# Graph network: three edge-attention layers, then one linear edge-sum layer

A Trainium2 kernel in raw Bass, and a series of changes to it. Each change is traced through the code, then its result is given.

Each layer walks the sorted edges in 98 turns of 16 edges per partition, with two buffer sets chosen by `k`. In a turn the Pool queue gathers most source rows by indirect DMA, while the PE fetches the remaining `GE` blocks with one-hot matmuls into `pG`, accumulating three bf16 parts of each fp32 value. The Vector engine picks the wanted row out of each product in `select_rows`, the Activation engine copies it to `xl` in `rows_copied`, and the Vector engine runs the segmented scans. The fourth pass adds edge features from the PE in place of attention. Engines are ordered by counting semaphores such as `s_pg`, `s_sel`, `s_rows` and `s_used`, whose wait values are computed from layer, pair and `k`.

## The inputs

The reference program's inputs, by name, type and shape:

~~~text
x: float32 [6250, 64]
src: int32 [200000]
dst: int32 [200000]
edge_attr_16: float32 [200000, 16]
L0_gnn_Wl1: float32 [64, 64]
L0_gnn_Wr1: float32 [64, 64]
L0_gnn_a1: float32 [4, 16]
L0_gnn_b1: float32 [64]
L0_gnn_Wl2: float32 [64, 64]
L0_gnn_Wr2: float32 [64, 64]
L0_gnn_a2: float32 [4, 16]
L0_gnn_b2: float32 [64]
L0_gnn_Wl3: float32 [64, 64]
L0_gnn_Wr3: float32 [64, 64]
L0_gnn_a3: float32 [4, 16]
L0_gnn_b3: float32 [64]
L1_gnn_W_edge: float32 [64, 16]
L1_gnn_b_edge: float32 [64]
L1_gnn_W1: float32 [64, 64]
L1_gnn_b1: float32 [64]
L1_gnn_gamma: float32 [64]
L1_gnn_beta: float32 [64]
L1_gnn_W2: float32 [64, 64]
L1_gnn_b2: float32 [64]
~~~

## The kernel

This version passes the check below. Parts that the changes do not touch are left out, as marked.

~~~python
from contextlib import ExitStack
import numpy as np
import concourse.bass as bass
from concourse import mybir
ALU = mybir.AluOpType
ACT = mybir.ActivationFunctionType
AX = mybir.AxisListType
F32 = mybir.dt.float32
BF16 = mybir.dt.bfloat16
I16 = mybir.dt.int16
I32 = mybir.dt.int32
P = 128
N, C, H, O = 6250, 64, 4, 16
E, KE = 200000, 16
LAYERS = 3
G = 16
J = 1568
TURNS = J // G
PAIRS = TURNS // 2
SHARES = ((0, 2), (2, 3))
GE = SHARES[-1][1]
GD = G - GE
GEL = (3, 3)
EP = P * J
B = 49
NB = P * B
GB = 7
GROUPS = B // GB
EC = GE * P
ROUND = 1.5 * 2.0 ** 23
G1 = G + 1
HO = O + 1
HALF = HO // 2 + 1
V = H * HO
TW = C + H
WW = TW + C
ROW = V + H
SR = 196
SROWS = EP // SR
ZERO_ROW = EP
NEG = -1.0e38
EPS = 1e-5
SLOPE = 0.2
LAST_PAD = N - (P - 1) * B
def build(nc, t):
    with ExitStack() as ctx:
        def sb(name, shape, dt=F32):
            return ctx.enter_context(nc.sbuf_tensor("sb_" + name, shape, dt))
        def sem(name):
            return ctx.enter_context(nc.semaphore(name))
        def two(name):
            return [sem(f"{name}{k}") for k in range(2)]
        xl_table = nc.dram_tensor("xl_table", (NB, TW), F32, kind="Internal").ap()
        xr_table = nc.dram_tensor("xr_table", (NB, C), F32, kind="Internal").ap()
        marks = nc.dram_tensor("marks", (EP + NB, C), F32, kind="Internal").ap()
        state_rows = nc.dram_tensor("state_rows", (EP + 1 + P, ROW), F32, kind="Internal").ap()
        agg_rows = nc.dram_tensor("agg_rows", (EP + 1 + P, C), F32, kind="Internal").ap()
        splitters = nc.dram_tensor("splitters", (SROWS,), I32, kind="Internal").ap()
        ranks = nc.dram_tensor("ranks", (1 + NB,), I32, kind="Internal").ap()
        codes = nc.dram_tensor("codes", (TURNS, EC), I16, kind="Internal").ap()
        hots = nc.dram_tensor("hots", (TURNS, P, GB * EC), BF16, kind="Internal").ap()
# ... lines 62 to 66 left out
        XL = sb("XL", [P, B, TW])
        XR = sb("XR", [P, B, C])
# ... lines 69 to 152 left out
        pe_code = lr[0:TURNS].rearrange("p g c -> p (g c)")[:, 0:EC // 2].bitcast(I16)
        pe_src_r = lr[:].rearrange("p g c -> p (g c)")[:, EC:EC + TURNS * GE].bitcast(I32)
        src_r_flat = src_r[:, 0, :]
        v_turn = v_in[:, :, 1:G1]
        v_heads = v_turn[:, 0:C, :].rearrange("p (o h) g -> p g h o", h=H)
        v_denom = v_turn[:, C:V, :]
        v_lin = v_in[:, 0:C, :]
        lin_run = s_run[:, 0:C, :]
        zT = wide[0:C, 0:NB]
        uT = wide[0:C, NB:2 * NB]
        pG = ctx.enter_context(nc.psum_tensor("pG", [P, 4, 512], F32))
        pT, pP = pG[:, 0:2, :], pG[:, 2:4, :]
        pB = ctx.enter_context(nc.psum_tensor("pB", [P, 2048], F32))
        xr = pB[:, 0:C * G].rearrange("p (c g) -> p c g", g=G)
        at = C * G
        f_flat = pB[:, at:at + HALF * H * G1]
        f_half = f_flat.rearrange("p (o h g) -> p o h g", h=H, g=G1)
        at += HALF * H * G1
        w_turn = pB[:, at:at + H * G].rearrange("p (h g) -> p h g", h=H)
        a_turn = pB[:, at + H * G:at + H * G + C]
        pE = pB[:, 0:1024]
        same_half = pB[:, C * G:C * G + C // 2 * G1]
        hT = xl[0:C, 0].rearrange("p g c -> p (g c)")[:, 0:GB * P].rearrange("p (i q) -> p i q", i=GB)
        bn = sb("bn", [C, 10])
        group_sum = sb("group_sum", [C, GROUPS + 1])
# ... lines 178 to 222 left out
        def chain(eng, signal, base=0):
            count = [0]
            def done(ins):
                count[0] += 1
                ins.then_inc(signal, 1)
            def last():
                eng.wait_ge(signal, base + count[0])
            return done, last, count
        K_TURN, K_ENDS, K_NODE = 5, 11, 4 * GROUPS
        block = ctx.enter_context(nc.Block())
        @block.sync
        def _(sp):
# ... lines 235 to 248 left out
            sp.dma_start(w_gat[:, :, 0:C], t["w_left"]).then_inc(s_weights, 16)
            sp.dma_start(w_gat[:, :, TW:WW], t["w_right"]).then_inc(s_weights, 16)
            sp.dma_start(a_all[:, :], t["a_rows"].partition_broadcast(P)).then_inc(s_weights, 16)
            sp.dma_start(b_all[:, :], t["b_rows"].partition_broadcast(P)).then_inc(s_weights, 16)
# ... lines 253 to 276 left out
            def load_mark(turn, k):
                sp.dma_start(mark[:, k].rearrange("p g c -> p (g c)"),
                             marks_runs[:, bass.ds(turn * (G * C), G * C)]).then_inc(s_mark[k], 16)
            def load_attr(turn, k):
                sp.dma_start(attr[:, k, :], t["attr_t"][bass.ds(turn, 1)].rearrange("a p q -> (a p) q")).then_inc(s_attr[k], 16)
            def load_idx(turn, k):
                sp.dma_start(idx[:, k, :], t["src_edges"][:, bass.ds(turn * G, G)]).then_inc(s_idx[k], 16)
            def load_hot(turn, k):
                sp.dma_start(one_hot[k].rearrange("p m e -> p (m e)"),
                             hots[bass.ds(turn, 1)].rearrange("a p e -> (a p) e")).then_inc(s_hot_in[k], 16)
            def attention_loads(turn_all, use, ahead, k, fresh, last):
                if not last:
                    sp.wait_ge(s_xr, turn_all + 1)
                    load_mark(ahead, k)
                sp.wait_ge(s_xl[k], (use + 1) * (16 * GD))
                load_idx(ahead, k)
                if fresh and not last:
                    sp.wait_ge(s_hot[k], use + 2)
                    sp.dma_start(hots[bass.ds(ahead, 1)].rearrange("a p e -> (a p) e"),
                                 one_hot[k].rearrange("p m e -> p (m e)")).then_inc(s_hot_out[k], 16)
                else:
                    sp.wait_ge(s_pg[1], turn_all + 1)
                    load_hot(ahead, k)
            def load_code(turn, k):
                sp.dma_start(code[k], codes[bass.ds(turn, 1), :].rearrange("a e -> (a e)").partition_broadcast(P)
                             ).then_inc(s_code[k], 16)
            def tables_out(l):
                for g in range(GROUPS):
                    sl = slice(g * GB, (g + 1) * GB)
                    sp.wait_ge(s_xlxr, l * GROUPS + (g + 1))
                    sp.dma_start(xl_table.rearrange("(p b) c -> p b c", p=P)[:, sl, :], XL[:, sl, :]).then_inc(s_tab_l, 16)
                    sp.dma_start(xr_table.rearrange("(p b) c -> p b c", p=P)[:, sl, :], XR[:, sl, :]).then_inc(s_tab_r, 16)
                sp.wait_ge(s_marked, (l + 1) * (16 * B))
                sp.sem_inc(s_passed, 1)
                for k in range(2):
                    sp.dma_start(mark[:, k].rearrange("p g c -> p (g c)"),
                                 marks_runs[:, k * (G * C):(k + 1) * (G * C)]).then_inc(s_mark[k], 16)
# ... lines 314 to 320 left out
            for k in range(2):
                sp.wait_ge(s_hot_out[k], 16 * PAIRS)
                attention_loads(TURNS - 2 + k, PAIRS - 1, k, k, True, True)
            with sp.Fori(1, LAYERS) as l:
                tables_out(l)
# ... lines 326 to 328 left out
                for k in range(2):
                    attention_loads(l * TURNS + (TURNS - 2 + k), l * PAIRS + (PAIRS - 1), k, k, False, True)
            sp.wait_ge(s_gin, 2)
            sp.dma_start(xl_table.rearrange("(p b) c -> p (b c)", p=P), XL[:].rearrange("p b c -> p (b c)")).then_inc(s_tab_l, 16)
            for k in range(2):
                sp.dma_start(attr[:, k, :], t["attr_t"][k]).then_inc(s_attr[k], 16)
            with sp.Fori(0, PAIRS - 1) as i:
                for k in range(2):
                    sp.wait_ge(s_xl[k], (i + 1) * (16 * (G - GEL[k])) + LAYERS * PAIRS * 16 * GD)
                    load_idx(2 * i + (2 + k), k)
                    sp.wait_ge(s_pg[0], 2 * i + (LAYERS * TURNS + k + 1))
                    sp.sem_inc(s_passed, 1)
                    sp.wait_ge(s_pg[1], 2 * i + (LAYERS * TURNS + k + 1))
                    load_hot(2 * i + (2 + k), k)
                    sp.wait_ge(s_ea[k], i + 1)
                    load_attr(2 * i + (2 + k), k)
            result = t["out"].rearrange("(p b) c -> p b c", p=P)
            for g in range(GROUPS):
                sl = slice(g * GB, (g + 1) * GB)
                sp.wait_ge(s_final, g + 1)
                sp.dma_start(result[:, sl, :], XR[:, sl, :]).then_inc(s_result, 16)
            sp.wait_ge(s_result, 16 * GROUPS)
        @block.gpsimd
        def _(pool):
            def gather(dst, table, index):
                return pool.indirect_dma_start(out=dst, out_offset=None, in_=table,
                                               in_offset=bass.IndirectOffsetOnAxis(ap=index, axis=0))
            def scatter(table, index, src):
                return pool.indirect_dma_start(out=table, out_offset=bass.IndirectOffsetOnAxis(ap=index, axis=0),
                                               in_=src, in_offset=None)
            for g in range(GROUPS):
                pool.wait_ge(s_srow, g + 1)
# ... lines 361 to 363 left out
            pool.wait_ge(s_index, 1)
            def turn_gathers(use, k, blocks):
                pool.wait_ge(s_used[k], use)
                pool.wait_ge(s_idx[k], (use + 1) * 16)
                pool.sem_inc(s_passed, 1)
                for j in blocks:
                    gather(xl[:, k, j, :], xl_table, idx[:, k, j:j + 1]).then_inc(s_xl[k], 16)
            with pool.Fori(0, LAYERS) as l:
                for g in range(GROUPS):
# ... lines 373 to 408 left out
        def place(psum, i):
            return psum[:, i // 4, (i % 4) * P:(i % 4 + 1) * P]
        def product_place(i):
            return pG[:, 2 + i // 3, (i % 3) * WW:(i % 3 + 1) * WW] if i < 6 else pB[:, 0:WW]
        @block.tensor
        def _(pe):
            pe.wait_ge(s_const, 64)
            pe.wait_ge(s_contT, 1)
            pe.transpose(pT[:, 0, 0:P], cont_in[:, 0, :], ident[:, :])
            pe.transpose(pT[:, 0, P:2 * P], cont_in[:, 1, :], ident[:, :]).then_inc(s_contT, 1)
            pe.wait_ge(s_weights, 16 * 9)
            pe.wait_ge(s_contT, 3)
            def pe_gather(copied, q, k):
                pe.wait_ge(s_rows[q], copied)
                pe.sem_inc(s_passed, 1)
                for a in range(*SHARES[q]):
                    for m in range(GB):
                        for part in range(3):
                            product = pe.matmul(pG[:, a, 0:GB * TW], one_hot[k][:, m, a * P:(a + 1) * P],
                                                xl_part[part][:, m * GB * TW:(m + 1) * GB * TW],
                                                start=(m == 0 and part == 0), stop=(m == GB - 1 and part == 2))
                product.then_inc(s_pg[q], 1)
            def attention_layer(l, first):
                for g in range(GROUPS):
                    pe.wait_ge(s_h, l * GROUPS + (g + 1))
# ... lines 434 to 441 left out
                    for i in range(GB):
                        product = pe.matmul(product_place(i), hT[:, i, :], w_gat[:, bass.ds(l, 1), :].rearrange("c a w -> c (a w)"),
                                            start=True, stop=True)
                    product.then_inc(s_pp, 1)
                pe.wait_ge(s_parts, (l + 1) * GROUPS)
                pe.sem_inc(s_passed, 1)
                with pe.Fori(0, PAIRS) as i:
                    for k in range(2):
                        if first:
                            pe.wait_ge(s_hot[k], i + 1)
                        else:
                            pe.wait_ge(s_hot_in[k], (l * PAIRS + i) * 16 - (PAIRS - 1) * 16)
                        pe.sem_inc(s_passed, 1)
                        for q in range(len(SHARES)):
                            pe_gather(l * TURNS + 2 * i + k, q, k)
                pe.wait_ge(s_fin, l + 1)
                pe.sem_inc(s_passed, 1)
                pe.transpose(pT[0:V, 0, 0:P], fin_s[:, :], ident[:, :])
                pe.transpose(pT[0:V, 0, P:2 * P], fin_m[:].rearrange("p o h -> p (o h)"), ident[:, :]).then_inc(s_finT, 1)
                pe.wait_ge(s_rsc, l + 1)
                pe.sem_inc(s_passed, 1)
                pe.transpose(pP[:, 0, 0:V], rs[0:V, 0:P], ident[0:V, 0:V])
                pe.transpose(pP[:, 0, P:P + V], rm[0:V, 0:P], ident[0:V, 0:V]).then_inc(s_rback, 1)
            attention_layer(0, True)
            with pe.Fori(1, LAYERS) as l:
                attention_layer(l, False)
            pe.wait_ge(s_wblk, 16 * 8)
            pe.wait_ge(s_parts, (LAYERS + 1) * GROUPS)
            pe.sem_inc(s_passed, 1)
            with pe.Fori(0, PAIRS) as i:
                for k in range(2):
                    pe.wait_ge(s_hot_in[k], i * 16 + ((LAYERS - 1) * PAIRS + 1) * 16)
                    pe.sem_inc(s_passed, 1)
                    pe_gather(2 * i + (LAYERS * TURNS + k), 0, k)
                    if GEL[k] > 2:
                        pe_gather(2 * i + (LAYERS * TURNS + k), 1, k)
                    pe.wait_ge(s_attr[k], (i + 1) * 16)
                    pe.wait_ge(s_ea_used, 2 * i + k)
                    pe.sem_inc(s_passed, 1)
                    for q in range(2):
                        product = pe.matmul(pE[:, q * 512:(q + 1) * 512], attr[:, k, q * P:(q + 1) * P], w_blk[:, :],
                                        start=True, stop=True)
                    product.then_inc(s_ea[k], 1)
            pe.wait_ge(s_fin, LAYERS + 1)
            pe.transpose(pT[0:C, 0, 0:P], fin_s[:, 0:C], ident[:, :]).then_inc(s_finT, 1)
# ... lines 487 to 502 left out
            for g in range(GROUPS):
# ... lines 504 to 506 left out
                for i in range(GB):
                    b = g * GB + i
                    product = pe.matmul(pT[:, i // 4, (i % 4) * P:(i % 4) * P + C], zT[:, b * P:(b + 1) * P], w2t[:, :],
                                        start=True, stop=True)
                product.then_inc(s_o, 1)
        @block.scalar
        def _(act):
            def copy(out, in_):
                return act.activation(out, in_, ACT.Copy)
            act.wait_ge(s_zero, 1)
# ... lines 517 to 519 left out
                act.dma_start(table[ZERO_ROW:ZERO_ROW + 1, :], zeros[0:1, 0:width]).then_inc(s_filled, 16)
                act.dma_start(table[ZERO_ROW + 1:ZERO_ROW + 1 + P, :], zeros[:, 0:width]).then_inc(s_filled, 16)
            with act.Fori(0, J * C // (B * C)) as i:
                act.dma_start(marks_runs[:, bass.ds(i * (B * C), B * C)], zeros[:, 0:B * C]).then_inc(s_filled, 16)
            act.wait_ge(s_std, 1)
            act.activation(stat[:, 2, :], stat[:, 1, :], ACT.Sqrt).then_inc(s_std, 1)
            def rows_copied(selected, used, q, k):
                act.wait_ge(s_sel[q], selected)
                act.wait_ge(s_used[k], used)
                lo, hi = SHARES[q]
                copy(xl[:, k, GD + lo:GD + hi, :], pG[:, lo:hi, 0:TW]).then_inc(s_rows[q], 1)
            def turn_masks(turn, k):
                copy(pick_turn[:, k], pick[:, :, bass.ds(turn * GE, GE)]).then_inc(s_mask, 1)
            def spread_same(scanned, turn):
                act.wait_ge(s_xr, scanned)
                copy(same_c[:, :, 1:G], same[:, bass.ds(turn, 1), 2:G1].to_broadcast([P, C, G - 1])).then_inc(s_same, 1)
            def spread_neg(turn):
                copy(neg_h[:, :, :], neg[:, bass.ds(turn, 1), :].to_broadcast([P, H, G1])).then_inc(s_e_carried, 1)
            def turn_marks(marked, k):
                act.wait_ge(s_mark[k], marked)
                copy(xr[:, :, 1:G], mark[:, k, 1:G, :].rearrange("p g c -> p c g")).then_inc(s_xrin, 1)
            def hand_out(all_done, stored, turn, k, attention):
                act.wait_ge(s_sums, all_done)
                act.wait_ge(s_stored[k], stored)
                rows = turn_out[:, k].rearrange("p g r -> p (g r)")
                if attention:
                    copy(turn_out[:, k, :, V:ROW], m_run[:, k, :, 1:G1].rearrange("p h g -> p g h"))
                    copy(turn_out[:, k, :, 0:V], s_run[:, :, 1:G1].rearrange("p v g -> p g v")).then_inc(s_out, 1)
                    target = state_runs[:, bass.ds(turn * (G * ROW), G * ROW)]
                else:
                    rows = rows[:, 0:G * C]
                    copy(rows.rearrange("p (g c) -> p g c", g=G), lin_run[:, :, 1:G1].rearrange("p c g -> p g c")).then_inc(s_out, 1)
                    target = agg_runs[:, bass.ds(turn * (G * C), G * C)]
                act.wait_ge(s_out, all_done)
                act.dma_start(target, rows).then_inc(s_stored[k], 16)
            def attention_turn(l, i, k, first=False, last=False):
                use = l * PAIRS + i
                turn = 2 * i + k
                turn_all = l * TURNS + 2 * i + k
                if not last:
                    spread_same(turn_all + 1, turn + 1)
                rows_copied(turn_all + 1, use, 1, k)
                if not first:
                    hand_out(turn_all, (use + k - 1) * 16, turn - 1, 1 - k, True)
                if not last:
                    act.wait_ge(s_added, turn_all + 1)
                    copy(xr_carry[:, :].unsqueeze(2), xr[:, :, G - 1:G]).then_inc(s_xr_carried, 1)
                if not first:
                    copy(v_in[:, :, 0:1], s_run[:, :, G:G1]).then_inc(s_v_carried, 1)
                if not last:
                    act.wait_ge(s_xr_carried, l * (TURNS - 1) + turn + 1)
                    act.sem_inc(s_passed, 1)
                    turn_marks((use + k + 1) * 16, 1 - k)
                act.wait_ge(s_sums, turn_all)
                act.wait_ge(s_args, turn_all + 1)
                act.activation(w_turn, wf_arg[:, 0], ACT.Exp)
                act.activation(f_half[:, :, :, 1:G1], wf_arg[:, 1].unsqueeze(1).to_broadcast([P, HALF, H, G]), ACT.Exp).then_inc(s_w, 1)
                act.activation(v_denom, wf_arg[:, 0], ACT.Exp).then_inc(s_f, 1)
                if not last:
                    copy(e_in[:, 0, :, 0:1], m_run[:, k, :, G:G1])
                    spread_neg(turn + 1)
                    turn_masks(turn + 1, 1 - k)
                    rows_copied(turn_all + 2, use + k, 0, 1 - k)
            def attention_layer(l):
                for g in range(GROUPS):
                    act.wait_ge(s_hT, l * GROUPS + (g + 1))
                    copy(hT[:, 0:4, :], pT[0:C, 0, :].rearrange("p (i q) -> p i q", i=4))
                    copy(hT[:, 4:GB, :], pT[0:C, 1, 0:3 * P].rearrange("p (i q) -> p i q", i=3)).then_inc(s_hTc, 1)
                    act.wait_ge(s_pp, l * GROUPS + (g + 1))
                    for lo, both in ((0, pG[:, 2, 0:3 * WW]), (3, pG[:, 3, 0:3 * WW]), (6, pB[:, 0:WW])):
# ... lines 590 to 606 left out
                attention_turn(l, PAIRS - 1, 0)
                attention_turn(l, PAIRS - 1, 1, last=True)
                hand_out((l + 1) * TURNS, (l + 1) * (16 * PAIRS) - 16, TURNS - 1, 1, True)
                act.wait_ge(s_rarg, l + 1)
                act.activation(rf[0:V, :], ra[0:V, 0, :], ACT.Exp)
# ... lines 612 to 614 left out
            with act.Fori(0, LAYERS) as l:
                attention_layer(l)
            act.wait_ge(s_std, 3)
            act.activation(stat[:, 2, :], stat[:, 1, :], ACT.Sqrt).then_inc(s_std, 1)
            def linear_turn(i, k, first=False):
                use = i + LAYERS * PAIRS
                turn = 2 * i + k
                turn_all = 2 * i + (k + LAYERS * TURNS)
                act.wait_ge(s_sel[0], turn_all)
                act.wait_ge(s_sel[1], turn_all)
                turn_masks(turn, k)
                rows_copied(turn_all + 1, use, 0, k)
                if GEL[k] > 2:
                    rows_copied(turn_all + 1, use, 1, k)
                act.wait_ge(s_sums, turn_all)
                copy(same_half.rearrange("p (c g) -> p c g", g=G1), same[:, bass.ds(turn, 1), :].to_broadcast([P, C // 2, G1]))
                copy(v_lin[:, :, 0:1], lin_run[:, :, G:G1]).then_inc(s_same, 1)
                act.wait_ge(s_lin, turn + 1)
                act.activation(v_lin[:, :, 1:G1], s[:].rearrange("p g c -> p c g"), ACT.Relu).then_inc(s_lin_relu, 1)
                if not first:
                    hand_out(turn_all, (use + k - 1) * 16, turn - 1, 1 - k, False)
            act.wait_ge(s_gin, 4)
            linear_turn(0, 0, first=True)
            linear_turn(0, 1)
            with act.Fori(1, PAIRS) as i:
# ... lines 640 to 642 left out
            for g in range(GROUPS):
                act.wait_ge(s_zT, g + 1)
                copy(zT[:, g * GB * P:(g * GB + 4) * P], pT[0:C, 0, :])
                copy(zT[:, (g * GB + 4) * P:(g + 1) * GB * P], pT[0:C, 1, 0:3 * P]).then_inc(s_zTc, 1)
                act.wait_ge(s_u, g + 1)
                for half, (lo, n) in enumerate(((0, 4), (4, 3))):
# ... lines 649 to 662 left out
        def _(dve):
            tt, ts, cp, red = dve.tensor_tensor, dve.tensor_scalar, dve.tensor_copy, dve.tensor_reduce
            def over(ap, n):
                return ap.unsqueeze(len(ap.shape)).to_broadcast(list(ap.shape) + [n])
            def blocks(ap, n):
                return ap.unsqueeze(1).to_broadcast([P, n] + list(ap.shape[1:]))
            done, last, steps = chain(dve, s_pro)
            def layernorm(dst, src, std_before, done, last):
                done(red(stat[:, 0, :], src, AX.X, ALU.add)); last()
                done(ts(stat[:, 0, :], stat[:, 0, :], 1.0 / C, None, ALU.mult)); last()
                centred = XL[:, :, 0:C]
                done(tt(centred, src, over(stat[:, 0, :], C), ALU.subtract)); last()
                done(tt(dst, centred, centred, ALU.mult)); last()
                done(red(stat[:, 1, :], dst, AX.X, ALU.add)); last()
                ts(stat[:, 1, :], stat[:, 1, :], 1.0 / C, EPS, ALU.mult, ALU.add).then_inc(s_std, 1)
                dve.wait_ge(s_std, std_before + 2)
                done(dve.reciprocal(stat[:, 3, :], stat[:, 2, :])); last()
                return dve.scalar_tensor_tensor(out=dst, in0=centred, scalar=0.0, in1=over(stat[:, 3, :], C),
                                                op0=ALU.max, op1=ALU.mult)
# ... lines 682 to 725 left out
            for n_i, tmp, out in ((pe_src, pe_tmp, pe_code), (pe_src_r, src_r_flat, src_r_flat)):
                done(ts(tmp, n_i, 1.0 / GB, -3.0 / GB, ALU.mult, ALU.add)); last()
                done(ts(tmp, tmp, ROUND, None, ALU.add)); last()
                if out is pe_code:
                    ts(out, tmp, -ROUND, None, ALU.add).then_inc(s_code_cut, 1)
                else:
                    done(ts(tmp, tmp, -ROUND, -float(GB), ALU.add, ALU.mult)); last()
# ... lines 733 to 768 left out
            done(ts(last_edge[:, :], ranks_f[:, 0, :], -1.0, None, ALU.add)); last()
            done(ts(ranks_f[:, 3, :], node_no[:, :], float(EP), None, ALU.add)); last()
            done(tt(ranks_f[:, 3, :], ranks_f[:, 3, :], ranks_f[:, 1, :], ALU.subtract)); last()
            done(tt(ranks_f[:, 3, :], ranks_f[:, 3, :], ranks_f[:, 2, :], ALU.mult)); last()
# ... lines 773 to 776 left out
            def build_one_hot(built, k):
                dve.wait_ge(s_code[k], (built + 1) * 16)
                dve.wait_ge(s_hot_out[k], built * 16)
                dve.sem_inc(s_passed, 1)
                for m in range(GB):
                    ins = ts(one_hot[k][:, m, :], code[k], code_no[:, m:m + 1], None, ALU.is_equal)
                ins.then_inc(s_hot[k], 1)
            def select_rows(gathered, masked, selects, k, q):
                dve.wait_ge(s_mask, masked)
                dve.sem_inc(s_passed, 1)
                dve.wait_ge(s_pg[q], gathered)
                dve.sem_inc(s_passed, 1)
                lo, hi = SHARES[q]
                mask = [pick_turn[:, k, stage, lo:hi] for stage in range(3)]
                rows = pG[:, lo:hi, :]
                dve.copy_predicated(rows[:, :, 0:3 * TW], over(mask[0], 3 * TW), rows[:, :, 4 * TW:7 * TW]).then_inc(s_pick, 1)
                dve.wait_ge(s_pick, selects * 2 + 1)
                dve.sem_inc(s_passed, 1)
                dve.copy_predicated(rows[:, :, 0:2 * TW], over(mask[1], 2 * TW), rows[:, :, 2 * TW:4 * TW]).then_inc(s_pick, 1)
                dve.wait_ge(s_pick, selects * 2 + 2)
                dve.sem_inc(s_passed, 1)
                dve.copy_predicated(rows[:, :, 0:TW], over(mask[2], TW), rows[:, :, TW:2 * TW]).then_inc(s_sel[q], 1)
            def cut_parts(g, base):
                done, last, steps = chain(dve, s_part_steps, base + g * 4)
                src = XL[:, g * GB:(g + 1) * GB, :].rearrange("p b c -> p (b c)")
                sl = slice(g * GB * TW, (g + 1) * GB * TW)
                done(cp(xl_part[0][:, sl], src)); last()
                done(tt(left[:, 0, :], src, xl_part[0][:, sl], ALU.subtract)); last()
                done(cp(xl_part[1][:, sl], left[:, 0, :])); last()
                done(tt(left[:, 1, :], left[:, 0, :], xl_part[1][:, sl], ALU.subtract)); last()
                cp(xl_part[2][:, sl], left[:, 1, :]).then_inc(s_parts, 1)
            def scan_xr(turn_all, turn, k, carried):
                dve.wait_ge(s_xrin, turn_all + 1)
                if carried is not None:
                    dve.wait_ge(s_xr_carried, carried)
                dve.scalar_tensor_tensor(out=xr[:, :, 0], in0=xr_carry[:, :], scalar=same[:, turn, 1:2].rearrange("p a b -> p (a b)"), in1=mark[:, k, 0, :],
                                         op0=ALU.mult, op1=ALU.add).then_inc(s_xr_begun, 1)
                dve.wait_ge(s_xr_begun, turn_all + 1)
                dve.wait_ge(s_same, turn_all + 1)
                xr_flat = xr.rearrange(flat3)
                dve.tensor_tensor_scan(xr_flat, same_c[:].rearrange(flat3), xr_flat, 0.0, ALU.mult, ALU.add).then_inc(s_xr, 1)
            def scan_sums(turn_all, carried, attention=True, used=None, k=0):
                if attention:
                    dve.wait_ge(s_used[k], used)
                    dve.wait_ge(s_f, turn_all + 1)
                    if carried is not None:
                        dve.wait_ge(s_v_carried, carried)
                    factors, cuts = f_flat, ((0, HALF * H), (HALF * H, V))
                else:
                    factors, cuts = same_half, ((0, C // 2), (C // 2, C))
                dve.wait_ge(s_out, turn_all)
                for lo, hi in cuts:
                    n = (hi - lo) * G1
                    ins = dve.tensor_tensor_scan(s_run[:, lo:hi, :].rearrange(flat3), factors[:, 0:n],
                                                 v_in[:, lo:hi, :].rearrange(flat3), 0.0, ALU.mult, ALU.add)
                ins.then_inc(s_sums, 1)
            def attention_turn(l, i, k, first=False, second=False, last_turn=False, build=False):
                use = l * PAIRS + i
                turn = 2 * i + k
                turn_all = l * TURNS + 2 * i + k
                before = l * TURNS + (2 * i + (k - 1))
                carried = None if second else l * (TURNS - 1) + (2 * i + (k - 1))
                done, last, steps = chain(dve, s_turn, turn_all * K_TURN)
                select_rows(turn_all + 1, turn_all + 1, turn_all * 2 + 1, k, 1)
                if not first:
                    scan_sums(before, carried, used=use + k, k=1 - k)
                if build:
                    build_one_hot(i + 1, k)
                dve.wait_ge(s_xr, turn_all + 1)
                for q in range(len(SHARES)):
                    dve.wait_ge(s_rows[q], turn_all + 1)
                dve.wait_ge(s_xl[k], (use + 1) * (16 * GD))
                tt(s[:], xl[:, k, :, 0:C], xr.rearrange("p c g -> p g c"), ALU.add).then_inc(s_added, 1)
                dve.wait_ge(s_added, turn_all + 1)
                done(dve.scalar_tensor_tensor(out=lr[:], in0=s[:], scalar=0.0, in1=blocks(a_turn, G), op0=ALU.max, op1=ALU.mult)); last()
                e_turn = e_in[:, 0, :, 1:G1]
                done(red(e_turn.rearrange("p h g -> p g h"), lr[:].rearrange("p g (h o) -> p g h o", h=H), AX.X, ALU.add)); last()
                done(tt(e_turn, e_turn, xl[:, k, :, C:TW].rearrange("p g h -> p h g"), ALU.add)); last()
                dve.wait_ge(s_e_carried, turn_all + 1)
                done(dve.tensor_tensor_scan(m_run[:, k].rearrange(flat3), neg_h[:].rearrange(flat3), e_in[:, 0].rearrange(flat3),
                                            0.0, ALU.add, ALU.max)); last()
                done(tt(e_in[:, 1, :, 1:G1], m_run[:, k, :, 0:G], neg_h[:, :, 1:G1], ALU.add)); last()
                tt(wf_arg[:], e_in[:, :, :, 1:G1], blocks(m_run[:, k, :, 1:G1], 2), ALU.subtract).then_inc(s_args, 1)
                if not last_turn:
                    scan_xr(turn_all + 1, bass.ds(turn + 1, 1), 1 - k, l * (TURNS - 1) + turn + 1)
                    select_rows(turn_all + 2, turn_all + 2, turn_all * 2 + 2, 1 - k, 0)
                dve.wait_ge(s_w, turn_all + 1)
                dve.wait_ge(s_sums, turn_all)
                tt(v_heads, xl[:, k, :, 0:C].rearrange("p g (h o) -> p g h o", h=H), over(w_turn.rearrange("p h g -> p g h"), O),
                   ALU.mult).then_inc(s_used[k], 1)
                assert steps[0] == K_TURN, steps[0]
            def attention_layer(l, build):
                for g in range(GROUPS):
                    dve.wait_ge(s_xlxr, l * GROUPS + (g + 1))
                    cut_parts(g, l * (4 * GROUPS))
                ts(a_turn, a_all[:, bass.ds(l * C, C)], 1.0 - SLOPE, None, ALU.mult)
                dve.memset(e_in[:, 0, :, 0:1], NEG)
                dve.memset(v_in[:, :, 0:1], 0.0)
# ... lines 875 to 877 left out
                dve.sem_inc(s_passed, 1)
                scan_xr(l * TURNS, slice(0, 1), 0, None)
                select_rows(l * TURNS + 1, l * TURNS + 1, l * (2 * TURNS), 0, 0)
                attention_turn(l, 0, 0, first=True, build=build)
                attention_turn(l, 0, 1, second=True, build=build)
                with dve.Fori(1, PAIRS - 1) as i:
                    for k in range(2):
                        attention_turn(l, i, k, build=build)
                attention_turn(l, PAIRS - 1, 0)
                attention_turn(l, PAIRS - 1, 1, last_turn=True)
                scan_sums(l * TURNS + (TURNS - 1), (l + 1) * (TURNS - 1), used=(l + 1) * PAIRS, k=1)
                dve.wait_ge(s_sums, (l + 1) * TURNS)
                dve.sem_inc(s_passed, 1)
                run_ends(l)
            def run_ends(l):
                done, last, steps = chain(dve, s_ends, l * K_ENDS)
                done(cp(fin_s[:, :], s_run[:, :, G]))
                cp(fin_m[:], blocks(m_run[:, 1, :, G], HO)).then_inc(s_fin, 1)
                last()
                dve.wait_ge(s_finT, l + 1)
                done(dve.tensor_tensor_scan(rm[0:V, 1:P + 1], cont_neg[0:V, :], pT[0:V, 0, P:2 * P], NEG, ALU.add, ALU.max)); last()
                done(tt(ra[0:V, 0, :], rm[0:V, 0:P], rm[0:V, 1:P + 1], ALU.subtract)); last()
                done(tt(ra[0:V, 0, :], ra[0:V, 0, :], cont_neg[0:V, :], ALU.add)); last()
                tt(ra[0:V, 1, :], pT[0:V, 0, P:2 * P], rm[0:V, 1:P + 1], ALU.subtract).then_inc(s_rarg, 1)
                dve.wait_ge(s_rexp, l + 1)
                done(tt(rt[0:V, :], rt[0:V, :], pT[0:V, 0, 0:P], ALU.mult)); last()
                dve.tensor_tensor_scan(rs[0:V, 1:P + 1], rf[0:V, :], rt[0:V, :], 0.0, ALU.mult, ALU.add).then_inc(s_rsc, 1)
                dve.wait_ge(s_rback, l + 1)
                done(cp(carry_in[:], pP[:, 0, 0:2 * P].rearrange("p (a v) -> p a v", a=2)[:, :, 0:V])); last()
                dve.wait_ge(s_local, (l + 1) * 16)
                carried_m = carry_in[:, 1, :].rearrange("p (o h) -> p o h", h=H)
                local_m = blocks(local[:, V:ROW], HO)
                done(tt(mm[:], carried_m, local_m, ALU.max)); last()
                mw_h = mw[:].rearrange("p a (o h) -> p a o h", h=H)
                tt(mw_h[:, 0], local_m, mm[:], ALU.subtract)
                tt(mw_h[:, 1], carried_m, mm[:], ALU.subtract).then_inc(s_marg, 1)
                dve.wait_ge(s_mexp, l + 1)
                done(tt(mw[:, 0, :], mw[:, 0, :], local[:, 0:V], ALU.mult))
                done(tt(mw[:, 1, :], mw[:, 1, :], carry_in[:, 0, :], ALU.mult)); last()
                done(cp(mend[:, V:ROW], mm[:, 0, :]))
                done(tt(mend[:, 0:V], mw[:, 0, :], mw[:, 1, :], ALU.add)); last()
                dve.sem_inc(s_mend, 1)
                assert steps[0] == K_ENDS, steps[0]
                done, last, steps = chain(dve, s_node, l * K_NODE)
                for g in range(GROUPS):
                    sl = slice(g * GB, (g + 1) * GB)
                    dve.wait_ge(s_nrow[g], (l + 1) * (16 * GB))
                    done(ts(recip[:, sl, :], node_rows[:, sl, C:V], 1e-16, None, ALU.add)); last()
                    done(dve.reciprocal(recip[:, sl, :], recip[:, sl, :])); last()
                    done(tt(h[:, sl, :].rearrange("p b (h o) -> p b o h", h=H),
                            node_rows[:, sl, 0:C].rearrange("p b (o h) -> p b o h", h=H),
                            recip[:, sl, :].unsqueeze(2).to_broadcast([P, GB, O, H]), ALU.mult)); last()
                    done(tt(h[:, sl, :], h[:, sl, :], blocks(b_all[:, bass.ds(l * C, C)], GB), ALU.add)); last()
                    ts(h[:, sl, :], h[:, sl, :], floor_all[:, bass.ds(l, 1)], None, ALU.max).then_inc(s_h, 1)
                assert steps[0] == K_NODE, steps[0]
            for k in range(2):
                build_one_hot(0, k)
            prologue_steps = steps[0]
            attention_layer(0, True)
            with dve.Fori(1, LAYERS) as l:
                attention_layer(l, False)
# ... lines 939 to 944 left out
            dve.wait_ge(s_gin, 2)
            for g in range(GROUPS):
                cut_parts(g, LAYERS * 4 * GROUPS)
            tt(x[:], x[:], blocks(b2_all[:, :], B), ALU.add).then_inc(s_gin, 1)
            dve.memset(s_run[:], 0.0).then_inc(s_gin, 1)
            dve.wait_ge(s_gin, 4)
            def linear_turn(i, k, first=False):
                turn = 2 * i + k
                turn_all = 2 * i + (k + LAYERS * TURNS)
                selects = 4 * i + (2 * k + 2 * LAYERS * TURNS)
                select_rows(turn_all + 1, turn_all + 1, selects, k, 0)
                if GEL[k] > 2:
                    select_rows(turn_all + 1, turn_all + 1, selects + 1, k, 1)
                if not first:
                    dve.wait_ge(s_lin_relu, turn)
                    dve.wait_ge(s_same, turn_all)
                    scan_sums(2 * i + (LAYERS * TURNS + k - 1), None, attention=False)
                dve.wait_ge(s_rows[0], turn_all + 1)
                if GEL[k] > 2:
                    dve.wait_ge(s_rows[1], turn_all + 1)
                dve.wait_ge(s_xl[k], (i + 1) * (16 * (G - GEL[k])) + LAYERS * PAIRS * 16 * GD)
                dve.wait_ge(s_ea[k], i + 1)
                tt(s[:], xl[:, k, :, 0:C], pE.rearrange("p (g c) -> p g c", g=G), ALU.add).then_inc(s_lin, 1)
                dve.wait_ge(s_lin, turn + 1)
                dve.sem_inc(s_used[k], 1)
                dve.sem_inc(s_ea_used, 1)
            linear_turn(0, 0, first=True)
            linear_turn(0, 1)
            with dve.Fori(1, PAIRS) as i:
# ... lines 974 to 976 left out
            dve.wait_ge(s_same, (LAYERS + 1) * TURNS)
            scan_sums((LAYERS + 1) * TURNS - 1, None, attention=False)
            dve.wait_ge(s_sums, (LAYERS + 1) * TURNS)
            cp(fin_s[:, 0:C], lin_run[:, :, G]).then_inc(s_fin, 1)
# ... lines 981 to 991 left out
            def node_sum(v3, ready):
                for g in range(GROUPS):
                    dve.wait_ge(ready, g + 1)
                    done(red(group_sum[:, g:g + 1], v3[:, g * GB:(g + 1) * GB, 0:P - 1], AX.XY, ALU.add))
                done(red(group_sum[:, GROUPS:], v3[:, 0:LAST_PAD, P - 1], AX.X, ALU.add)); last()
                done(red(bn[:, 0:1], group_sum[:, :], AX.X, ALU.add)); last()
            dve.wait_ge(s_weights, 16 * 9)
            node_sum(u3, s_uc)
            ts(bn[:, 2:3], bn[:, 0:1], -1.0 / N, None, ALU.mult).then_inc(s_mean, 1)
            dve.wait_ge(s_mean, 1)
            node_sum(z3, s_sq)
# ... lines 1003 to 1014 left out
def kernel(**inputs):
# ... lines 1016 to 1056 left out
    t = {k: nc.dram_tensor(k, v.shape, mybir.dt.from_np(v.dtype), kind="ExternalInput").ap() for k, v in data.items()}
    t["out"] = nc.dram_tensor("out", (NB, C), F32, kind="ExternalOutput").ap()
# ... lines 1059 to 1062 left out
~~~

## The check

Each version is built for the chip and then run in the instruction-level simulator with its race detector on. The run must end, and the outputs must be finite and agree with the reference within bounds. A version can fail by a data race (a PSUM bank conflict among them), a semaphore race, a deadlock, NaN or inf, wrong values, a read of memory that it has not written, or a refusal by the build. The simulator fills memory that was never written with NaN and refuses most reads of bytes that still belong to an earlier tile.

## Change 1, to the kernel above

~~~diff
--- before.py
+++ after.py
@@ -621,7 +621,7 @@
                 turn = 2 * i + k
                 turn_all = 2 * i + (k + LAYERS * TURNS)
                 act.wait_ge(s_sel[0], turn_all)
-                act.wait_ge(s_sel[1], turn_all)
+                act.wait_ge(s_sel[1], i + (LAYERS * TURNS + k))
                 turn_masks(turn, k)
                 rows_copied(turn_all + 1, use, 0, k)
                 if GEL[k] > 2:
~~~

The change makes the Activation engine's `linear_turn` wait on `s_sel[1]` for `i + (LAYERS * TURNS + k)` in place of `turn_all` before `turn_masks`. Two things are to be checked: whether every `select_rows` read of `pick_turn[:, k]` from two turns earlier is ordered before `turn_masks` rewrites it, and whether `rows_copied` reads `pG[:, 2:3]` only after its own turn's share 1 select.

With `GEL = (3, 3)` every linear turn on the Activation engine reaches `rows_copied(turn_all + 1, use, 1, k)`, which opens with `act.wait_ge(s_sel[q], selected)`. Write T for `turn_all`. The mask that turn T rewrites was last read by share 1 in turn T - 2, whose final `copy_predicated` brings `s_sel[1]` to T - 1; the two before it are covered by the `s_pick` waits. The Activation engine passed T - 1 inside turn T - 2 and T inside turn T - 1. For `i >= 1` the new line therefore asks for no more than is already known. For `i = 0` it gives 294 and 295, equal to `turn_all`, and 294 is one select for each of 3 × 98 attention turns. Share 0 reads stay behind `act.wait_ge(s_sel[0], turn_all)`.

The copy out of `pG[:, 2:3]` still takes `selected = turn_all + 1`. `s_sel[1]` stands at T before this turn's share 1 select, so only that select's third `copy_predicated` supplies T + 1. The Trainium skill's PSUM page says an increment attached to an engine instruction fires on completion, so the copy reads finished rows.

Verdict: it passes the check.

Result: the version passed the check.

## Change 2, on top of change 1

~~~diff
--- before.py
+++ after.py
@@ -474,7 +474,7 @@
                     pe.sem_inc(s_passed, 1)
                     pe_gather(2 * i + (LAYERS * TURNS + k), 0, k)
                     if GEL[k] > 2:
-                        pe_gather(2 * i + (LAYERS * TURNS + k), 1, k)
+                        pe_gather(i + LAYERS * TURNS, 1, k)
                     pe.wait_ge(s_attr[k], (i + 1) * 16)
                     pe.wait_ge(s_ea_used, 2 * i + k)
                     pe.sem_inc(s_passed, 1)
~~~

The change makes the linear layer's share 1 `pe_gather` wait on `s_rows[1]` for `i + LAYERS * TURNS` in place of `2 * i + (LAYERS * TURNS + k)`. Two things are to be checked: whether `select_rows` reads from `pG[:, 2:3]` only the products of its own turn, and whether `rows_copied` has read the previous turn's rows from that bank before the matmuls overwrite it.

Share 1 is block 2: 7 × 3 matmuls into `pG[:, a, 0:GB * TW]` with `a = 2`, the last adding one to `s_pg[1]`. `select_rows` of turn T waits for T + 1, and the Trainium skill's TensorE page says matmuls complete in program order, so its own products are all there. Keeping the next turn's products out is the task of the PE's wait on `s_rows[1]`.

That semaphore leaves the attention layers at 294 and gains one per linear turn. At `i = 0`, `k = 1` the new argument is 294, which held before the first linear turn's copy. The PE's remaining wait on the Activation engine before it is in `pe_gather(2 * i + (LAYERS * TURNS + k), 0, k)`, asking `s_rows[0]` for 295. The Activation engine signals that with its share 0 copy and issues the share 1 copy afterwards; `s_ea_used` is waited on only after both gathers.

So the first share 1 matmul of turn 295 writes bank 2 with turn 294's Activation copy from it unordered. The select is equally unfenced, but the copy waits for it and is the bank's latest access. The PSUM page says such overlap is not arbitrated.

Verdict: it fails with a data race.

Result: the version failed with a data race.

~~~text
PsumBankConflict: PSUM bank conflict (core 0): PE WRITE(pG) and the earlier Activation READ(pG) both use PSUM bank 2, partitions 0-31, and nothing orders them: the earlier instruction is Activation instruction #4619 and engine PE is only synchronized with Activation instructions through #4618. Two engines may not access one 2048-byte PSUM bank within the same 32-partition quadrant at the same time, reads included and whether or not their bytes overlap (here partitions 0-127 on Activation and 0-127 on PE): the bank is one single-ported RAM per partition and the hardware does not arbitrate. On trn2 the NEFF runs to completion and NRT reports TRAINIUM_NC_ERROR_TYPE_PSUM_COLLISION (NRT_EXEC_COMPLETED_WITH_ERR, code 1004), a colliding read can return corrupted data and a colliding Activation or DVE write is mostly dropped; measured for every pairing of a PE write, an Activation read or write and a DVE read or write in one block, clean across quadrants and across banks. Order the two with a semaphore wait, or put them on different banks. (neuron-cc's scheduler fences such pairs, in a pass concourse does not run; Tile serializes the accesses to each PSUM bank.)
[cut]
~~~

## Change 3, on top of change 1

This one passes the check and is taken as given; a later change starts from it.

~~~diff
--- before.py
+++ after.py
@@ -17,10 +17,10 @@
 J = 1568
 TURNS = J // G
 PAIRS = TURNS // 2
-SHARES = ((0, 2), (2, 3))
+SHARES = ((0, 2), (2, 4))
 GE = SHARES[-1][1]
 GD = G - GE
-GEL = (3, 3)
+GEL = (4, 2)
 EP = P * J
 B = 49
 NB = P * B
@@ -338,7 +338,7 @@
                     load_idx(2 * i + (2 + k), k)
                     sp.wait_ge(s_pg[0], 2 * i + (LAYERS * TURNS + k + 1))
                     sp.sem_inc(s_passed, 1)
-                    sp.wait_ge(s_pg[1], 2 * i + (LAYERS * TURNS + k + 1))
+                    sp.wait_ge(s_pg[1], i + (LAYERS * TURNS + 1))
                     load_hot(2 * i + (2 + k), k)
                     sp.wait_ge(s_ea[k], i + 1)
                     load_attr(2 * i + (2 + k), k)
@@ -474,7 +474,7 @@
                     pe.sem_inc(s_passed, 1)
                     pe_gather(2 * i + (LAYERS * TURNS + k), 0, k)
                     if GEL[k] > 2:
-                        pe_gather(2 * i + (LAYERS * TURNS + k), 1, k)
+                        pe_gather(i + LAYERS * TURNS, 1, k)
                     pe.wait_ge(s_attr[k], (i + 1) * 16)
                     pe.wait_ge(s_ea_used, 2 * i + k)
                     pe.sem_inc(s_passed, 1)
@@ -625,7 +625,7 @@
                 turn_masks(turn, k)
                 rows_copied(turn_all + 1, use, 0, k)
                 if GEL[k] > 2:
-                    rows_copied(turn_all + 1, use, 1, k)
+                    rows_copied(i + (LAYERS * TURNS + 1), use, 1, k)
                 act.wait_ge(s_sums, turn_all)
                 copy(same_half.rearrange("p (c g) -> p c g", g=G1), same[:, bass.ds(turn, 1), :].to_broadcast([P, C // 2, G1]))
                 copy(v_lin[:, :, 0:1], lin_run[:, :, G:G1]).then_inc(s_same, 1)
@@ -951,17 +951,17 @@
             def linear_turn(i, k, first=False):
                 turn = 2 * i + k
                 turn_all = 2 * i + (k + LAYERS * TURNS)
-                selects = 4 * i + (2 * k + 2 * LAYERS * TURNS)
+                selects = 3 * i + (2 * k + 2 * LAYERS * TURNS)
                 select_rows(turn_all + 1, turn_all + 1, selects, k, 0)
                 if GEL[k] > 2:
-                    select_rows(turn_all + 1, turn_all + 1, selects + 1, k, 1)
+                    select_rows(i + (LAYERS * TURNS + 1), turn_all + 1, selects + 1, k, 1)
                 if not first:
                     dve.wait_ge(s_lin_relu, turn)
                     dve.wait_ge(s_same, turn_all)
                     scan_sums(2 * i + (LAYERS * TURNS + k - 1), None, attention=False)
                 dve.wait_ge(s_rows[0], turn_all + 1)
                 if GEL[k] > 2:
-                    dve.wait_ge(s_rows[1], turn_all + 1)
+                    dve.wait_ge(s_rows[1], i + (LAYERS * TURNS + 1))
                 dve.wait_ge(s_xl[k], (i + 1) * (16 * (G - GEL[k])) + LAYERS * PAIRS * 16 * GD)
                 dve.wait_ge(s_ea[k], i + 1)
                 tt(s[:], xl[:, k, :, 0:C], pE.rearrange("p (g c) -> p g c", g=G), ALU.add).then_inc(s_lin, 1)
~~~

## Change 4, on top of change 3

~~~diff
--- before.py
+++ after.py
@@ -17,8 +17,8 @@
 J = 1568
 TURNS = J // G
 PAIRS = TURNS // 2
-SHARES = ((0, 2), (2, 4))
-GE = SHARES[-1][1]
+QUADS = 2
+GE = 2 * QUADS
 GD = G - GE
 GEL = (4, 2)
 EP = P * J
@@ -160,7 +160,7 @@
         lin_run = s_run[:, 0:C, :]
         zT = wide[0:C, 0:NB]
         uT = wide[0:C, NB:2 * NB]
-        pG = ctx.enter_context(nc.psum_tensor("pG", [P, 4, 512], F32))
+        pG = ctx.enter_context(nc.psum_tensor("pG", [P, GE, 512], F32))
         pT, pP = pG[:, 0:2, :], pG[:, 2:4, :]
         pB = ctx.enter_context(nc.psum_tensor("pB", [P, 2048], F32))
         xr = pB[:, 0:C * G].rearrange("p (c g) -> p c g", g=G)
@@ -421,7 +421,7 @@
             def pe_gather(copied, q, k):
                 pe.wait_ge(s_rows[q], copied)
                 pe.sem_inc(s_passed, 1)
-                for a in range(*SHARES[q]):
+                for a in range(2 * q, 2 * q + 2):
                     for m in range(GB):
                         for part in range(3):
                             product = pe.matmul(pG[:, a, 0:GB * TW], one_hot[k][:, m, a * P:(a + 1) * P],
@@ -452,7 +452,7 @@
                         else:
                             pe.wait_ge(s_hot_in[k], (l * PAIRS + i) * 16 - (PAIRS - 1) * 16)
                         pe.sem_inc(s_passed, 1)
-                        for q in range(len(SHARES)):
+                        for q in range(QUADS):
                             pe_gather(l * TURNS + 2 * i + k, q, k)
                 pe.wait_ge(s_fin, l + 1)
                 pe.sem_inc(s_passed, 1)
@@ -473,7 +473,7 @@
                     pe.wait_ge(s_hot_in[k], i * 16 + ((LAYERS - 1) * PAIRS + 1) * 16)
                     pe.sem_inc(s_passed, 1)
                     pe_gather(2 * i + (LAYERS * TURNS + k), 0, k)
-                    if GEL[k] > 2:
+                    if GEL[k] == 4:
                         pe_gather(i + LAYERS * TURNS, 1, k)
                     pe.wait_ge(s_attr[k], (i + 1) * 16)
                     pe.wait_ge(s_ea_used, 2 * i + k)
@@ -526,8 +526,7 @@
             def rows_copied(selected, used, q, k):
                 act.wait_ge(s_sel[q], selected)
                 act.wait_ge(s_used[k], used)
-                lo, hi = SHARES[q]
-                copy(xl[:, k, GD + lo:GD + hi, :], pG[:, lo:hi, 0:TW]).then_inc(s_rows[q], 1)
+                copy(xl[:, k, GD + 2 * q:GD + 2 * q + 2, :], pG[:, 2 * q:2 * q + 2, 0:TW]).then_inc(s_rows[q], 1)
             def turn_masks(turn, k):
                 copy(pick_turn[:, k], pick[:, :, bass.ds(turn * GE, GE)]).then_inc(s_mask, 1)
             def spread_same(scanned, turn):
@@ -624,7 +623,7 @@
                 act.wait_ge(s_sel[1], i + (LAYERS * TURNS + k))
                 turn_masks(turn, k)
                 rows_copied(turn_all + 1, use, 0, k)
-                if GEL[k] > 2:
+                if GEL[k] == 4:
                     rows_copied(i + (LAYERS * TURNS + 1), use, 1, k)
                 act.wait_ge(s_sums, turn_all)
                 copy(same_half.rearrange("p (c g) -> p c g", g=G1), same[:, bass.ds(turn, 1), :].to_broadcast([P, C // 2, G1]))
@@ -786,9 +785,8 @@
                 dve.sem_inc(s_passed, 1)
                 dve.wait_ge(s_pg[q], gathered)
                 dve.sem_inc(s_passed, 1)
-                lo, hi = SHARES[q]
-                mask = [pick_turn[:, k, stage, lo:hi] for stage in range(3)]
-                rows = pG[:, lo:hi, :]
+                mask = [pick_turn[:, k, stage, 2 * q:2 * q + 2] for stage in range(3)]
+                rows = pG[:, 2 * q:2 * q + 2, :]
                 dve.copy_predicated(rows[:, :, 0:3 * TW], over(mask[0], 3 * TW), rows[:, :, 4 * TW:7 * TW]).then_inc(s_pick, 1)
                 dve.wait_ge(s_pick, selects * 2 + 1)
                 dve.sem_inc(s_passed, 1)
@@ -815,9 +813,8 @@
                 dve.wait_ge(s_same, turn_all + 1)
                 xr_flat = xr.rearrange(flat3)
                 dve.tensor_tensor_scan(xr_flat, same_c[:].rearrange(flat3), xr_flat, 0.0, ALU.mult, ALU.add).then_inc(s_xr, 1)
-            def scan_sums(turn_all, carried, attention=True, used=None, k=0):
+            def scan_sums(turn_all, carried, attention=True):
                 if attention:
-                    dve.wait_ge(s_used[k], used)
                     dve.wait_ge(s_f, turn_all + 1)
                     if carried is not None:
                         dve.wait_ge(s_v_carried, carried)
@@ -839,11 +836,11 @@
                 done, last, steps = chain(dve, s_turn, turn_all * K_TURN)
                 select_rows(turn_all + 1, turn_all + 1, turn_all * 2 + 1, k, 1)
                 if not first:
-                    scan_sums(before, carried, used=use + k, k=1 - k)
+                    scan_sums(before, carried)
                 if build:
                     build_one_hot(i + 1, k)
                 dve.wait_ge(s_xr, turn_all + 1)
-                for q in range(len(SHARES)):
+                for q in range(QUADS):
                     dve.wait_ge(s_rows[q], turn_all + 1)
                 dve.wait_ge(s_xl[k], (use + 1) * (16 * GD))
                 tt(s[:], xl[:, k, :, 0:C], xr.rearrange("p c g -> p g c"), ALU.add).then_inc(s_added, 1)
@@ -885,7 +882,7 @@
                         attention_turn(l, i, k, build=build)
                 attention_turn(l, PAIRS - 1, 0)
                 attention_turn(l, PAIRS - 1, 1, last_turn=True)
-                scan_sums(l * TURNS + (TURNS - 1), (l + 1) * (TURNS - 1), used=(l + 1) * PAIRS, k=1)
+                scan_sums(l * TURNS + (TURNS - 1), (l + 1) * (TURNS - 1))
                 dve.wait_ge(s_sums, (l + 1) * TURNS)
                 dve.sem_inc(s_passed, 1)
                 run_ends(l)
@@ -953,14 +950,14 @@
                 turn_all = 2 * i + (k + LAYERS * TURNS)
                 selects = 3 * i + (2 * k + 2 * LAYERS * TURNS)
                 select_rows(turn_all + 1, turn_all + 1, selects, k, 0)
-                if GEL[k] > 2:
+                if GEL[k] == 4:
                     select_rows(i + (LAYERS * TURNS + 1), turn_all + 1, selects + 1, k, 1)
                 if not first:
                     dve.wait_ge(s_lin_relu, turn)
                     dve.wait_ge(s_same, turn_all)
                     scan_sums(2 * i + (LAYERS * TURNS + k - 1), None, attention=False)
                 dve.wait_ge(s_rows[0], turn_all + 1)
-                if GEL[k] > 2:
+                if GEL[k] == 4:
                     dve.wait_ge(s_rows[1], i + (LAYERS * TURNS + 1))
                 dve.wait_ge(s_xl[k], (i + 1) * (16 * (G - GEL[k])) + LAYERS * PAIRS * 16 * GD)
                 dve.wait_ge(s_ea[k], i + 1)
~~~

The change replaces `SHARES` by `QUADS` and `2 * q` slices, sizes `pG` by `GE`, and takes the `s_used[k]` wait out of `scan_sums`. Two things are to be checked: whether the `2 * q` slices and `GEL[k] == 4` tests pick the same blocks and turns as before, and whether the write of `v_heads` is ordered before each attention `scan_sums` reads `v_in`.

`QUADS = 2` gives `GE = 4`, and `2 * q:2 * q + 2` is 0:2 and 2:4, the former shares, in the matmul range, the masks, `pG` and the `xl` destination. `GEL = (4, 2)` makes `GEL[k] == 4` true only for `k = 0`, as `GEL[k] > 2` was. Blocks and turns are unchanged.

`v_heads` is rows 0 to 63 of `v_in`, written by the `tt` that ends `attention_turn`; the first cut of `scan_sums` reads rows 0 to 35. Inside the loop, `select_rows` for share 1 stands between them, and its `s_pick` waits are on Vector instructions later than the write, so that order holds. After `attention_turn(l, PAIRS - 1, 1, last_turn=True)` the scan follows directly.

In layer 0 that scan waits for `s_f` at 98, `s_v_carried` at 97 and `s_out` at 97. All three come from the Activation engine, and none of its instructions behind them waits for this `tt`; only `s_used[1]` records it. The Trainium skill's VectorE page says the drain between two Vector instructions does not make such a read safe, so the scan reads `v_in` unordered after its write.

Verdict: it fails with a data race.

Result: the version failed with a data race.

~~~text
RaceCondition: Single-core race (core 0)
READ(sb_v_in) without proper synchronization with prior op WRITE(sb_v_in) which is DVE instruction #2641, but this READ is only synchronized with DVE instructions through #2640.
Prior Instruction I-3858 : DVE TensorTensor wait:S[sums_scanned]>=97 out=[dt.float32@sb_v_in_set+1:[[1156, 128], [1, 16], [17, 4], [68, 16]]] in=[dt.float32@sb_xl_set+1088:[[2176, 128], [68, 16], [1, 64]], dt.float32@pB_set+1636:[[2048, 128], [1, 16], [16, 4], [0, 16]]] op=AluOpType.mult  update:S[xl_used1]++1
[cut]
~~~

## Change 5, to the kernel above

~~~diff
--- before.py
+++ after.py
@@ -338,7 +338,7 @@
                     load_idx(2 * i + (2 + k), k)
                     sp.wait_ge(s_pg[0], 2 * i + (LAYERS * TURNS + k + 1))
                     sp.sem_inc(s_passed, 1)
-                    sp.wait_ge(s_pg[1], 2 * i + (LAYERS * TURNS + k + 1))
+                    sp.wait_ge(s_pg[1], i + (LAYERS * TURNS + 1))
                     load_hot(2 * i + (2 + k), k)
                     sp.wait_ge(s_ea[k], i + 1)
                     load_attr(2 * i + (2 + k), k)
~~~

The change makes the linear loop on the sync queue wait on `s_pg[1]` for `i + (LAYERS * TURNS + 1)` in place of `2 * i + (LAYERS * TURNS + k + 1)` before `load_hot`. Two things are to be checked: whether the share 1 matmuls of that turn have finished reading `one_hot[k]` before `load_hot` overwrites it, and whether the `s_pg[0]` wait covers the share 0 reads.

In this kernel `GEL = (3, 3)`, so every linear turn runs share 1: 21 matmuls on columns 256 to 383 of each `one_hot[k][:, m, ...]`, the last adding one to `s_pg[1]`. The count is 294 after the attention layers, 295 after linear turn 0 and 296 after turn 1. `load_hot(2 * i + (2 + k), k)` overwrites all of `one_hot[k]`. At `i = 0`, `k = 0` the new argument is 295 and right. At `i = 0`, `k = 1` it is again 295, already reached by turn 0, while turn 1's share 1 ends at 296.

The preceding `s_pg[0]` wait asks for 296 there. The Trainium skill's TensorE page says matmuls complete in program order, so all 42 share 0 matmuls of turn 1 have read `one_hot[1]`. The 21 share 1 matmuls follow the matmul that carries that increment, so it says nothing of them.

That step's other wait before the load is on `s_xl[1]`, raised by Pool gathers, and the `s_ea[0]` wait of the `k = 0` step covers the PE through turn 0 alone. The load into `one_hot[1]` can therefore start once share 0 is done, and its writes are unordered with the share 1 matmuls still reading that buffer.

Verdict: it fails with a data race.

Result: the version failed with a data race.

~~~text
RaceCondition: Single-core race (core 0)
WRITE(sb_wide) without proper synchronization with prior op READ(sb_wide) which is PE instruction #18940, but this WRITE is only synchronized with PE instructions through #18937. The current op is SDMA packets on HWDGE queue of SP (qSPDynamicHW) engines 0,1,2,3,4,5,6,7,8,9,10,11,12,13,14,15 (#1066 on engine 0).
Prior Instruction I-2111 :  PE Matmult out=[dt.float32@pG_set+1024:[[2048, 128], [1, 476]]] in=[dt.bfloat16@sb_wide_set+6664:[[25600, 128], [1, 476]], dt.bfloat16@sb_wide_set+12940:[[25600, 128], [1, 128]]] start_tensor_calc=False stop_tensor_calc=False tile_size=(128, 128) tile_position=(0, 0) 
[cut]
~~~
